# A change to a kernel

A Trainium2 kernel in raw Bass. Each change is traced through the code before it is run; then its result is given, and at the end why.

## The inputs

The reference program's inputs, by name, type and shape:

~~~text
x: float32 [32, 64, 128]
ctx_1024: float32 [32, 64, 128]
L0_xattn_W_Q: float32 [16, 128, 8]
L0_xattn_W_K: float32 [16, 128, 8]
L0_xattn_W_V: float32 [16, 128, 8]
L0_xattn_g_w: float32 [128, 128]
L0_xattn_g_b: float32 [128]
L0_xattn_out_w: float32 [128, 128]
L0_xattn_out_b: float32 [128]
L0_ffn_Wg: float32 [128, 8]
L0_ffn_bg: float32 [8]
L0_ffn_W1: float32 [8, 128, 512]
L0_ffn_b1: float32 [8, 512]
L0_ffn_W2: float32 [8, 512, 128]
L0_ffn_b2: float32 [8, 128]
~~~

## The kernel

This version passes the check below. Parts that the changes do not touch are left out, as marked.

~~~python
from contextlib import ExitStack
import numpy as np
import concourse.bass as bass
from concourse import mybir
F32 = mybir.dt.float32
BF16 = mybir.dt.bfloat16
F16 = mybir.dt.float16
I32 = mybir.dt.int32
ALU = mybir.AluOpType
ACT = mybir.ActivationFunctionType
AX = mybir.AxisListType
P = 128
BATCH, SEQ, D = 32, 64, 128
HEADS, HD = 16, 8
TOKENS = BATCH * SEQ
TILES = TOKENS // P
UNIT = 2 * P
UNITS = TOKENS // UNIT
PARTS = [(0, 4), (4, 8), (8, 12), (12, 14), (14, 16)]
EARLY_ROUTED = 12
PIECES = [0, UNIT, 2 * UNIT, 4 * UNIT, 6 * UNIT, 8 * UNIT]
PIECE_OF = [0, 1, 2, 2, 3, 3, 4, 4]
SWAPS = 3
UB = UNIT // SEQ
GROUPS = 4
GH = HEADS // GROUPS
Q = 32
QUARTER = TOKENS // 4
QT = TILES // 4
EXPERTS, HIDDEN = 8, 512
HC = HIDDEN // P
PAIRS = TILES + EXPERTS - 1
ROW = 2 * D + EXPERTS + 1
PACK = 2 * EXPERTS
EPS = 1e-5
STRIPS = 2
SW = GH * HD // STRIPS
CONST_PARTS = [("centre_all", P), ("rotary_k", 2 * SEQ), ("rotary_q", 2 * SEQ), ("head_in_group", GH), ("head_parity", STRIPS), ("eps", 1),
               ("centre", P), ("causal", SEQ), ("head_mean", HEADS), ("before", P), ("ones", P),
               ("iota", P), ("token_number", TILES), ("expert_rank", EXPERTS), ("ident", P)]
CONST_AT, _at = {}, 0
for _name, _width in CONST_PARTS:
    CONST_AT[_name] = (_at, _width)
    _at += _width
CONST_WIDTH = _at
ROTARY_FROM = CONST_AT["rotary_k"][0]
CENTRE_FROM = CONST_AT["centre"][0]
EARLY_CONSTS = CONST_AT["head_mean"][0]
BEFORE_IDENT = CONST_AT["ident"][0]
ATTN_WEIGHTS = ["q", "q_pair_swapped", "k", "k_pair_swapped", "gate", "v_transposed", "out_plain"]
WIDE = D + EXPERTS
def build(nc, x, x_t, ctx, w_attn, w_out, g_b, out_b, w_gate, b_gate, w1, b1, w2, b2, consts, out):
    stack = ExitStack()
    with stack:
        def sb(name, shape, dt=F32):
            return stack.enter_context(nc.sbuf_tensor(name, shape, dt))
        def bank(name):
            return stack.enter_context(nc.psum_tensor(name, [P, 512], F32))[:, :]
        def sem(name):
            return stack.enter_context(nc.semaphore(name))
        token_rows = nc.dram_tensor("token_rows", [TOKENS, ROW], F32, kind="Internal").ap()
        cst = sb("cst", [P, BEFORE_IDENT])
        wat = sb("wat", [P, len(ATTN_WEIGHTS), P])
        wq_centred = sb("wq_centred", [P, 2, P])
        wgv_centred = sb("wgv_centred", [P, 2, P])
        to_x1 = sb("to_x1", [P, WIDE])
        out_wide = sb("out_wide", [P, WIDE])
# ... lines 68 to 72 left out
        router_w = sb("router_w", [P, EXPERTS])
# ... lines 74 to 82 left out
        rstd = sb("rstd", [P, TILES])
        head_eps = sb("head_eps", [P, TILES])
        ctxT = sb("ctxT", [P, TOKENS])
        q_parts = sb("q_parts", [P, 2, UNIT])
        k_parts = sb("k_parts", [P, 2, UNIT])
        q_sum = [sb(f"q_sum{r}", [P, UNIT]) for r in range(2)]
        k_sum = [sb(f"k_sum{r}", [P, UNIT]) for r in range(2)]
        q_heads = [sb(f"q_heads{r}", [P, GH, UNIT]) for r in range(2)]
        strips = [sb(f"strips{r}", [P, STRIPS * (UNIT + SW)]) for r in range(2)]
        minus_half = sb("minus_half", [P, QT])
# ... lines 93 to 104 left out
        qk = [rows_flat[:, 4 * UNIT * b:4 * UNIT * b + 4 * UNIT].rearrange("p (s n) -> p s n", s=2) for b in range(SWAPS)]
# ... lines 106 to 154 left out
        score_banks = stack.enter_context(nc.psum_tensor("score_banks", [P, GROUPS, 512], F32))
        product_banks = stack.enter_context(nc.psum_tensor("product_banks", [P, 2, 512], F32))
        bank_x, bank_y = bank("bank_x"), bank("bank_y")
# ... lines 158 to 163 left out
        def const(name, *dims):
            at, width = CONST_AT[name]
            part = to_x1[:, 0:D] if name == "ident" else cst[:, at:at + width]
            if dims:
                part = part.rearrange("p (a b) -> p a b", a=dims[0])
            return part
# ... lines 170 to 176 left out
        swapped = [sem(f"swapped{b}") for b in range(SWAPS)]
# ... lines 178 to 182 left out
        wq_done, wq_copied, wgv_done, wgv_copied = map(sem, ("wq_done", "wq_copied", "wgv_done", "wgv_copied"))
        q_done, k_done, gv_done = map(sem, ("q_done", "k_done", "gv_done"))
        q_rotated, k_rotated, q_summed, k_summed = map(sem, ("q_rotated", "k_rotated", "q_summed", "k_summed"))
        qk_done, qk_copied, k_multiplied = map(sem, ("qk_done", "qk_copied", "k_multiplied"))
        qh_done, late_qh_done, values_copied, gv_copied = map(sem, ("qh_done", "late_qh_done", "values_copied", "gv_copied"))
        last_gate_projected, last_gate_copied = map(sem, ("last_gate_projected", "last_gate_copied"))
        gate_biased, gate_done = map(sem, ("gate_biased", "gate_done"))
        scores_done, sim_done, av_done = map(sem, ("scores_done", "sim_done", "av_done"))
        even_done, ret_done = map(sem, ("even_done", "ret_done"))
# ... lines 192 to 206 left out
        START = 2
# ... lines 208 to 210 left out
        def _(sp):
            x_tiles = x.rearrange("(t p) d -> p t d", p=P)
            def load_x(c):
                sp.dma_start(x_all[:, QT * c:QT * c + QT, :], x_tiles[:, QT * c:QT * c + QT, :]).then_inc(x_in[c], 16)
            def load_xT(c):
                cols = slice(PIECES[c], PIECES[c + 1])
                sp.dma_start(xT[:, cols], x_t[:, cols]).then_inc(xT_in[c], 16)
            def load_ctx(c):
                cols = slice(PIECES[c], PIECES[c + 1])
                sp.dma_start(ctxT[:, cols], ctx[:, cols]).then_inc(ctx_in[c], 16)
            def swap_pairs(m):
                b = m % SWAPS
                sp.wait_ge(qk_copied, m - 1)
                for odd in range(2):
                    sp.dma_start(qk[b][odd:P:2, 1, :], qk[b][1 - odd:P:2, 0, :]).then_inc(swapped[b], 16)
            sp.dma_start(wat[:, 0:2, :], w_attn[:, 0:2, :]).then_inc(q_w_in, 16)
            load_ctx(0)
            load_xT(0)
            load_ctx(1)
            load_xT(1)
            sp.dma_start(wat[:, 4:7, :], w_attn[:, 4:7, :]).then_inc(late_w_in, 16)
            load_x(0)
            load_xT(2)
            load_ctx(2)
            load_x(1)
            load_xT(3)
            load_ctx(3)
            load_x(2)
# ... lines 239 to 244 left out
            sp.dma_start(router_bias[:, :], b_gate.partition_broadcast(P)).then_inc(bias_in, 16)
            sp.dma_start(router_w[:, :], w_gate).then_inc(bias_in, 16)
            sp.dma_start(out_wide[:, 0:D], w_out).then_inc(bias_in, 16)
            swap_pairs(3)
            sp.dma_start(cst[:, EARLY_CONSTS:BEFORE_IDENT], consts[:, EARLY_CONSTS:BEFORE_IDENT]).then_inc(late_consts_in, 16)
            sp.dma_start(to_x1[:, 0:D], consts[:, BEFORE_IDENT:CONST_WIDTH]).then_inc(late_consts_in, 16)
            part = EXPERTS * HIDDEN // 4
            for m in range(4, UNITS):
                swap_pairs(m)
                cols = slice(part * (m - 4), part * (m - 3))
                sp.dma_start(w1_all[:, cols], w1[:, cols]).then_inc(expert_w_in, 16)
                sp.dma_start(w2_all[:, cols], w2[:, cols]).then_inc(expert_w_in, 16)
            sp.dma_start(b1_all[:, :], b1).then_inc(expert_w_in, 16)
            sp.dma_start(b2_all[:, :], b2.partition_broadcast(P)).then_inc(expert_w_in, 16)
# ... lines 259 to 266 left out
        def _(pool):
            for count in ring_counts:
                pool.sem_inc(count, START)
            for r in range(2):
                pool.memset(strips[r][:, :], 0.0).then_inc(strips_zeroed, 1)
            pool.memset(minus_half[:, :], -0.5).then_inc(halves_set, 1)
            def multiply_k(m):
                b = m % SWAPS
                pool.wait_ge(swapped[b], 32 * ((m - 2) // SWAPS + 1))
                pool.wait_ge(k_summed, m)
                pool.tensor_tensor(k_parts[:, :, :].rearrange("p s (b i) -> p s b i", b=UB),
                                   qk[b][:, :, UNIT:2 * UNIT].rearrange("p s (b i) -> p s b i", b=UB),
                                   const("rotary_k", 2).unsqueeze(2).broadcast_to([P, 2, UB, SEQ]), ALU.mult
                                   ).then_inc(k_multiplied, 1)
            def add_k(m):
                if m < 2:
                    pool.wait_ge(k_rotated, m + 1)
                else:
                    pool.wait_ge(k_multiplied, m - 1)
                    pool.wait_ge(scores_done, m - 1)
                pool.tensor_tensor(k_sum[m % 2][:, :], k_parts[:, 0, :], k_parts[:, 1, :], ALU.add).then_inc(k_summed, 1)
            def add_q(m):
                pool.wait_ge(q_rotated, m + 1)
                if m >= 2:
                    pool.wait_ge(qh_done, m - 1)
                pool.tensor_tensor(q_sum[m % 2][:, :], q_parts[:, 0, :], q_parts[:, 1, :], ALU.add).then_inc(q_summed, 1)
            def add_gate_bias(m):
                if m == 0:
                    pool.wait_ge(gate_bias_in, 16)
                if m < UNITS - 1:
                    pool.wait_ge(gv_copied, m + 1)
                else:
                    pool.wait_ge(last_gate_copied, 1)
                pool.tensor_tensor(gate[:, 2 * m:2 * m + 2, :], gate[:, 2 * m:2 * m + 2, :],
                                   gate_bias[:, :].unsqueeze(1).broadcast_to([P, 2, D]), ALU.add).then_inc(gate_biased, 1)
            def roots(c):
                tiles = slice(QT * c, QT * c + QT)
                pool.wait_ge(var_done, c + 1)
                pool.tensor_scalar(var_eps[:, tiles], mean_var[:, tiles, 1], EPS, None, ALU.add).then_inc(var_eps_done, 1)
                pool.wait_ge(var_eps_done, c + 1)
                pool.wait_ge(halves_set, 1)
                pool.tensor_tensor(rstd[:, tiles], var_eps[:, tiles], minus_half[:, :], ALU.pow).then_inc(rstd_done, 1)
            def add_out_bias(c):
                pool.wait_ge(xT_in[c + 1], 16)
                pool.wait_ge(out_bias_in, 16)
                cols = slice(QUARTER * c, QUARTER * c + QUARTER)
                pool.tensor_scalar(xT_plus_b[:, cols], xT[:, cols], out_bias[:, 0:1], None, ALU.add
                                   ).then_inc(late_xb_done, 1)
            def square(g):
                cols = slice(QUARTER * g, QUARTER * g + QUARTER)
                pool.wait_ge(ret_done, 2 * g + 2)
                pool.tensor_tensor(squares[:, cols], retT[:, cols], retT[:, cols], ALU.mult).then_inc(squared, 1)
            def scale_gate(g):
                first, end = PARTS[g]
                pool.wait_ge(hrstd_done, g + 1)
                pool.wait_ge(gate_done, end // 2)
                pool.tensor_tensor(gate_rstd[:, first:end, :].rearrange("p t (h d) -> p t h d", d=HD),
                                   gate[:, first:end, :].rearrange("p t (h d) -> p t h d", d=HD),
                                   head_rstd[:, first:end, :].unsqueeze(3).broadcast_to([P, end - first, HEADS, HD]),
                                   ALU.mult).then_inc(gate_rstd_done, 1)
            def normalise2(g):
                pool.wait_ge(rstd2_done, g + 1)
                for t in range(*PARTS[g]):
                    last = pool.tensor_scalar(rows[:, t, 0:D], rows[:, t, D:2 * D], rstd2[:, t:t + 1], shift2[:, t:t + 1],
                                              ALU.mult, ALU.add)
                last.then_inc(xn2_done, 1)
# ... lines 333 to 335 left out
            add_q(1)
            roots(0)
            for m in range(UNITS - 2):
                multiply_k(m + 2)
                add_k(m + 2)
                add_q(m + 2)
                if m % 2 == 0:
                    roots(m // 2 + 1)
                if m == 0:
                    add_gate_bias(0)
                add_gate_bias(m + 1)
                if m in (3, 5):
                    square((m - 3) // 2)
            add_gate_bias(UNITS - 1)
            add_out_bias(2)
            square(2)
            add_out_bias(3)
            for g in range(4):
                scale_gate(g)
            for g in range(len(PARTS)):
                normalise2(g)
            last_row = pool.to_reg(TOKENS - 1)
            pool.wait_ge(indices_done, 1)
# ... lines 359 to 372 left out
        def _(act):
# ... lines 374 to 380 left out
            head_parity = const("head_parity")
            def split_q(m, planes):
                act.wait_ge(q_summed, m + 1)
                if m >= 2:
                    act.wait_ge(scores_done, m - 1)
                for g in planes:
                    last = nc.scalar.activation(q_heads[m % 2][:, g, :], q_sum[m % 2][:, :], ACT.Copy,
                                                scale=head_mask[:, g:g + 1])
                if GH - 1 in planes or m == 0:
                    last.then_inc(qh_done, 1)
            def copy_values(m):
                if m < 2:
                    act.wait_ge(strips_zeroed, 2)
                else:
                    act.wait_ge(av_done, 2 * (m - 1))
                act.wait_ge(gv_done, m + 1)
                into = strips[m % 2][:, :].rearrange("k (s w) -> k s w", s=STRIPS)[:, :, 0:UNIT]
                return nc.scalar.activation(
                    into.rearrange("k s (r f) -> k s r f", f=Q)[:, :, :, 0:SW],
                    bank_y[:, UNIT:2 * UNIT].rearrange("k (r s f) -> k s r f", s=STRIPS, f=SW), ACT.Copy
                    ).then_inc(values_copied, 1)
            def copy_gate(m, bank):
                act.wait_ge(rstd_done, m // 2 + 1)
                for j in range(2):
                    tile = 2 * m + j
                    last = nc.scalar.activation(gate[:, tile, :], bank[:, P * j:P * j + P], ACT.Copy,
                                                scale=rstd[:, tile:tile + 1])
                return last
            def close_gate(m):
                act.wait_ge(gate_biased, m + 1)
                nc.scalar.activation(gate[:, 2 * m:2 * m + 2, :], gate[:, 2 * m:2 * m + 2, :], ACT.Silu).then_inc(gate_done, 1)
            def copy_qk(m):
                act.wait_ge(qk_done, m - 1)
                if m - SWAPS >= 2:
                    act.wait_ge(k_multiplied, m - SWAPS - 1)
                    act.wait_ge(q_rotated, m - SWAPS + 1)
                nc.scalar.activation(qk[m % SWAPS][:, 0, :], bank_x, ACT.Copy).then_inc(qk_copied, 1)
            def even_heads(m):
                act.wait_ge(av_done, 2 * m + 2)
                if m >= 1:
                    act.wait_ge(ret_done, m)
                nc.scalar.activation(ret_sum[:, :].rearrange("p (b n) -> p b n", b=2), product_banks[:, :, 0:P],
                                     ACT.Copy, scale=head_parity[:, 0:1]).then_inc(even_done, 1)
            def square_unit(m):
                cols = slice(UNIT * m, UNIT * m + UNIT)
                act.wait_ge(ret_done, m + 1)
                nc.scalar.activation(squares[:, cols], retT[:, cols], ACT.Square).then_inc(last_squared, 1)
            def head_roots(g):
                act.wait_ge(hvar_done, max(g + 1, 2))
                act.wait_ge(floors_done, 1)
                for t in range(*PARTS[g]):
                    last = nc.scalar.activation(head_std[:, t, :], var_banks[g][:, HEADS * t:HEADS * t + HEADS], ACT.Sqrt,
                                                bias=head_eps[:, t:t + 1])
                last.then_inc(hstd_done, 1)
            def copy_x1(u):
                act.wait_ge(proj_done, u + 1)
                nc.scalar.activation(rows[:, 2 * u:2 * u + 2, D:2 * D + EXPERTS],
                                     x1_banks[u % 3].rearrange("p (j d) -> p j d", d=WIDE), ACT.Copy).then_inc(x1_done, 1)
            def roots2(g):
                first, end = PARTS[g]
# ... lines 441 to 446 left out
            act.wait_ge(rotary_in, 16)
            split_q(0, range(GH // 2))
            act.wait_ge(wgv_done, 1)
            nc.scalar.activation(wgv_centred[:, :, :], bank_x[:, 0:UNIT].rearrange("p (s f) -> p s f", s=2), ACT.Copy
                                 ).then_inc(wgv_copied, 1)
            split_q(1, range(GH - 1))
            copy_values(0)
            copy_qk(2)
            split_q(1, range(GH - 1, GH))
            copy_gate(0, bank_y).then_inc(gv_copied, 1)
            for m in range(UNITS - 1):
                if m >= 1:
                    split_q(m + 1, range(GH // 2))
                    even_heads(m - 1)
                    split_q(m + 1, range(GH // 2, GH - 1))
                if m + 3 < UNITS:
                    copy_qk(m + 3)
                if m >= 1:
                    split_q(m + 1, range(GH - 1, GH))
                if m < UNITS - 2:
                    copy_values(m + 1)
                    copy_gate(m + 1, bank_y).then_inc(gv_copied, 1)
                else:
                    copy_values(m + 1)
                    nc.scalar.activation(out_wide[:, D:WIDE], bank_y[:, 0:EXPERTS], ACT.Copy).then_inc(gv_copied, 1)
                if m == UNITS - 3:
                    act.wait_ge(last_gate_projected, 1)
                    copy_gate(UNITS - 1, bank_x)
                    nc.scalar.activation(to_x1[:, D:WIDE], bank_x[:, UNIT:UNIT + EXPERTS], ACT.Copy
                                         ).then_inc(last_gate_copied, 1)
                close_gate(m)
            close_gate(UNITS - 1)
            nc.scalar.activation(unused[:, 1:2], warm[:, 0:1], ACT.Sqrt)
            head_roots(0)
            even_heads(UNITS - 2)
            head_roots(1)
            square_unit(UNITS - 2)
            head_roots(2)
            even_heads(UNITS - 1)
            square_unit(UNITS - 1)
            act.wait_ge(late_consts_in, 32)
            nc.scalar.activation(before_ones[:, 0, :], const("before"), ACT.Copy).then_inc(converted, 1)
            head_roots(3)
            head_roots(4)
# ... lines 491 to 520 left out
        def _(dve):
# ... lines 522 to 529 left out
            def statistics(first, end):
                c = first // QT
                dve.wait_ge(x_in[c], 16)
                for t in range(first, end):
                    last = nc.vector.bn_stats(stats[:, t, :], x_all[:, t, :])
                chain(last)
                for t in range(first, end):
                    last = nc.vector.bn_aggr(mean_var[:, t, :], stats[:, t, :])
                if end == QT * c + QT:
                    last.then_inc(var_done, 1)
            def head_floor():
                dve.wait_ge(var_done, 4)
                nc.vector.tensor_scalar(head_eps[:, :], mean_var[:, :, 1], EPS, EPS, ALU.add, ALU.mult).then_inc(floors_done, 1)
            def add_out_bias(first, end):
                cols = slice(UNIT * first, UNIT * end)
                dve.wait_ge(out_bias_in, 16)
                for c in range(3):
                    dve.wait_ge(xT_in[c], 16)
                nc.vector.tensor_scalar(xT_plus_b[:, cols], xT[:, cols], out_bias[:, 0:1], None, ALU.add).then_inc(xb_done, 1)
            rotary = [const(f"rotary_{x}", 2).unsqueeze(2).broadcast_to([P, 2, UB, SEQ]) for x in "qk"]
            head_mask = const("head_in_group")
            head_parity = const("head_parity")
            def rotate(parts, bank, table):
                return nc.vector.tensor_tensor(
                    parts[:, :, :].rearrange("p s (b i) -> p s b i", b=UB),
                    bank[:, :].rearrange("p (s b i) -> p s b i", s=2, b=UB), table, ALU.mult)
            def rotate_k(m):
                dve.wait_ge(k_done, m + 1)
                dve.wait_ge(k_summed, m)
                rotate(k_parts, (bank_x, product_banks[:, 0, :])[m], rotary[1]).then_inc(k_rotated, 1)
            def rotate_q(m):
                if m < 2:
                    dve.wait_ge(q_done, m + 1)
                dve.wait_ge(q_summed, m)
                if m < 2:
                    rotate(q_parts, (bank_y, product_banks[:, 1, :])[m], rotary[0]).then_inc(q_rotated, 1)
                else:
                    dve.wait_ge(swapped[m % SWAPS], 32 * ((m - 2) // SWAPS + 1))
                    nc.vector.tensor_tensor(q_parts[:, :, :].rearrange("p s (b i) -> p s b i", b=UB),
                                            qk[m % SWAPS][:, :, 0:UNIT].rearrange("p s (b i) -> p s b i", b=UB),
                                            rotary[0], ALU.mult).then_inc(q_rotated, 1)
            def mask_scores(m, j):
                dve.wait_ge(scores_done, m + 1)
                if m >= 1:
                    dve.wait_ge(av_done, 2 * (m - 1) + j + 1)
                nc.vector.tensor_tensor(
                    sim[j][:, :, :].rearrange("p r (g i) -> p r g i", i=SEQ),
                    score_banks[:, :, UNIT * j:UNIT * j + UNIT].rearrange("p r (g i) -> p r g i", i=SEQ),
                    const("causal").unsqueeze(1).unsqueeze(1).broadcast_to([P, GROUPS, GH, SEQ]), ALU.mult
                    ).then_inc(sim_done, 1)
# ... lines 580 to 597 left out
            dve.wait_ge(causal_in, 16)
            for m in range(UNITS - 1):
                mask_scores(m, 0)
                if m == 1:
                    rotate_q(2)
                if m >= 1:
                    odd_heads(m - 1)
                mask_scores(m, 1)
                if m == 0:
                    statistics(QT, 2 * QT)
                if 1 <= m < UNITS - 2:
                    rotate_q(m + 2)
                if 1 <= m < 5:
                    statistics(2 * QT + 2 * (m - 1), 2 * QT + 2 * m)
            head_floor()
# ... lines 613 to 817 left out
        def _(pe):
            mm = nc.tensor.matmul
            ident = const("ident")
            def keep_warm(n, where=bank_y):
                for _ in range(n):
                    mm(where, warm[:, 0:P], warm[:, :], start=True, stop=True)
            def project_q(m, where):
                pe.wait_ge(xT_in[PIECE_OF[m]], 16)
                for s in range(2):
                    last = mm(where[:, s * UNIT:s * UNIT + UNIT], wq_centred[:, s, :], xT[:, m * UNIT:m * UNIT + UNIT],
                              start=True, stop=True)
                last.then_inc(q_done, 1)
            def project_k(m, where):
                pe.wait_ge(ctx_in[PIECE_OF[m]], 16)
                for s in range(2):
                    last = mm(where[:, s * UNIT:s * UNIT + UNIT], wat[:, 2 + s, :], ctxT[:, m * UNIT:m * UNIT + UNIT],
                              start=True, stop=True)
                last.then_inc(k_done, 1)
            def project_qk(m):
                pe.wait_ge(xT_in[PIECE_OF[m]], 16)
                pe.wait_ge(ctx_in[PIECE_OF[m]], 16)
                if m == 2:
                    pe.wait_ge(wgv_copied, 1)
                else:
                    pe.wait_ge(qk_copied, m - 2)
                mm(bank_x[:, 0:UNIT], wq_centred[:, 0, :], xT[:, m * UNIT:m * UNIT + UNIT], start=True, stop=True)
                mm(bank_x[:, UNIT:2 * UNIT], wat[:, 2, :], ctxT[:, m * UNIT:m * UNIT + UNIT], start=True, stop=True
                   ).then_inc(qk_done, 1)
            def project_gate(m, where):
                pe.wait_ge(xT_in[PIECE_OF[m]], 16)
                for j in range(2):
                    tile = 2 * m + j
                    last = mm(where[:, P * j:P * j + P], xT[:, P * tile:P * tile + P], wgv_centred[:, 0, :],
                              start=True, stop=True)
                return last
            def project_values(m, where):
                pe.wait_ge(ctx_in[PIECE_OF[m]], 16)
                for j in range(2):
                    tile = 2 * m + j
                    last = mm(where[:, UNIT + P * j:UNIT + P * j + P], ctxT[:, P * tile:P * tile + P], wgv_centred[:, 1, :],
                              start=True, stop=True)
                return last
            def scores(m):
                pe.wait_ge(qh_done, m + 1)
                pe.wait_ge(k_summed, m + 1)
                if m == 0:
                    pe.wait_ge(late_qh_done, 1)
                else:
                    pe.wait_ge(sim_done, 2 * m)
                for j in range(2):
                    for b in range(2):
                        keys = slice(P * j + SEQ * b, P * j + SEQ * b + SEQ)
                        queries = slice(P * b + SEQ * j, P * b + SEQ * j + SEQ)
                        for r in range(GROUPS):
                            rows_of = slice(Q * r, Q * r + Q)
                            last = mm(score_banks[SEQ * b:SEQ * b + SEQ, r, UNIT * j:UNIT * j + UNIT],
                                      k_sum[m % 2][rows_of, keys], q_heads[m % 2][rows_of, :, queries],
                                      start=True, stop=True)
                last.then_inc(scores_done, 1)
            def products(m, j):
                if j == 0:
                    pe.wait_ge(values_copied, m + 1)
                    if m >= 1:
                        pe.wait_ge(ret_done, m)
                pe.wait_ge(sim_done, 2 * m + j + 1)
                heads = GH // STRIPS
                for s in range(STRIPS):
                    for r in range(GROUPS):
                        for b in range(2):
                            keys = slice(SEQ * b, SEQ * b + SEQ)
                            at = UNIT * s + P * j + Q * r
                            out_of = product_banks[Q * r:Q * r + Q, b, 0:heads * P].rearrange(
                                "p (g j i) -> p g j i", g=heads, j=2)[:, :, j, :]
                            last = mm(out_of, strips[m % 2][keys, at:at + Q],
                                      sim[j][keys, r, heads * SEQ * s:heads * SEQ * s + heads * SEQ],
                                      start=(s == 0), stop=(s == STRIPS - 1))
                last.then_inc(av_done, 1)
            def head_variances(g):
                if g < 3:
                    pe.wait_ge(squared, g + 1)
                else:
                    pe.wait_ge(last_squared, g - 2)
                if g == 4:
                    pe.wait_ge(hstd_done, g)
                if g == 0:
                    pe.wait_ge(last_gate_copied, 1)
                if g == 2:
                    pe.wait_ge(gv_copied, UNITS)
                for t in range(*PARTS[g]):
                    last = mm(var_banks[g][:, HEADS * t:HEADS * t + HEADS], squares[:, P * t:P * t + P], const("head_mean"),
                              start=True, stop=True)
                last.then_inc(hvar_done, 1)
# ... lines 910 to 923 left out
            def start_x1(u):
                if u < 4:
                    pe.wait_ge(xb_done, u // 2 + 1)
                else:
                    pe.wait_ge(late_xb_done, u // 2 - 1)
                if u >= 3:
                    pe.wait_ge(x1_done, u - 2)
                for j in range(2):
                    tile = 2 * u + j
                    mm(x1_banks[u % 3][:, WIDE * j:WIDE * j + WIDE], xT_plus_b[:, P * tile:P * tile + P], to_x1[:, :],
                       start=(j == 0), stop=False)
# ... lines 935 to 945 left out
            mm(score_banks[:, 1, 0:UNIT].rearrange("p (s f) -> p s f", s=2), const("centre_all"), wat[:, 0:2, :],
               start=True, stop=True).then_inc(wq_done, 1)
            keep_warm(1)
            pe.wait_ge(k_w_in, 16)
            project_k(0, bank_x)
            pe.wait_ge(wq_copied, 1)
            project_q(0, bank_y)
            project_k(1, product_banks[:, 0, :])
            project_q(1, product_banks[:, 1, :])
            pe.wait_ge(late_w_in, 16)
            pe.wait_ge(causal_in, 16)
            pe.wait_ge(k_rotated, 1)
            mm(bank_x[:, 0:P], const("centre_all"), wat[:, 4, :], start=True, stop=True)
            mm(bank_x[:, P:UNIT], wat[:, 5, :], const("centre"), start=True, stop=True).then_inc(wgv_done, 1)
            for m in range(UNITS):
                scores(m)
                if m == 0:
                    pe.wait_ge(wgv_copied, 1)
                    pe.wait_ge(q_rotated, 1)
                    project_gate(0, bank_y)
                    project_values(0, bank_y).then_inc(gv_done, 1)
                    project_qk(2)
                else:
                    products(m - 1, 1)
                if m + 3 < UNITS:
                    project_qk(m + 3)
                if m + 1 < UNITS:
                    pe.wait_ge(gv_copied, m + 1)
                    if m + 2 < UNITS:
                        project_gate(m + 1, bank_y)
                    else:
                        pe.wait_ge(last_gate_copied, 1)
                        mm(bank_y[:, 0:EXPERTS], wat[:, 6, :], to_x1[:, D:WIDE], start=True, stop=True)
                    project_values(m + 1, bank_y).then_inc(gv_done, 1)
                if m == UNITS - 3:
                    pe.wait_ge(qk_copied, UNITS - 2)
                    project_gate(UNITS - 1, bank_x)
                    pe.wait_ge(bias_in, 48)
                    pe.wait_ge(late_consts_in, 32)
                    mm(bank_x[:, UNIT:UNIT + EXPERTS], const("centre_all"), router_w[:, :], start=True, stop=True
                       ).then_inc(last_gate_projected, 1)
                products(m, 0)
                if m == UNITS - 2:
                    head_variances(0)
                    head_variances(1)
                if m == UNITS - 1:
                    head_variances(2)
            products(UNITS - 1, 1)
            pe.wait_ge(sim_done, 2 * UNITS)
            start_x1(0)
            start_x1(1)
            turn(0)
            head_variances(3)
# ... lines 999 to 1074 left out
def constants():
# ... lines 1076 to 1092 left out
    q_tables = [(cos * scale).T[pair] * up, (sin * scale).T[pair] * up * sign]
    k_tables = [(cos / scale).T[pair] * down, (sin / scale).T[pair] * down * sign]
    mean_of_head = np.where(head[:, None] == np.arange(HEADS)[None, :], 1.0 / HD, 0.0)
    full = {
        "ident": np.eye(P),
        "rotary_q": np.concatenate(q_tables, axis=1),
        "rotary_k": np.concatenate(k_tables, axis=1),
        "causal": (p % SEQ)[:, None] <= pos[None, :],
        "head_in_group": (head % GH)[:, None] == np.arange(GH)[None, :],
        "head_parity": (head % STRIPS)[:, None] == np.arange(STRIPS)[None, :],
# ... lines 1103 to 1108 left out
        "iota": np.tile(p, (P, 1)),
        "token_number": P * np.arange(TILES)[None, :] + p[:, None],
        "expert_rank": np.tile(EXPERTS - np.arange(EXPERTS), (P, 1)),
# ... lines 1112 to 1114 left out
        at, width = CONST_AT[name]
        out[:, at:at + width] = full[name]
    return out
def kernel(x, ctx_1024, L0_xattn_W_Q, L0_xattn_W_K, L0_xattn_W_V, L0_xattn_g_w, L0_xattn_g_b, L0_xattn_out_w,
# ... lines 1119 to 1121 left out
    def per_head(w):
        return np.asarray(w).transpose(1, 0, 2).reshape(D, D)
# ... lines 1124 to 1145 left out
    for name, a in arrays.items():
        ins[f"in_{name}"] = np.ascontiguousarray(a)
        args.append(nc.dram_tensor(f"in_{name}", a.shape, mybir.dt.from_np(a.dtype), kind="ExternalInput").ap())
    out = nc.dram_tensor("out", (TOKENS, D), F32, kind="ExternalOutput").ap()
# ... lines 1150 to 1153 left out
~~~

## The check

Each version is built for the chip and then run in the instruction-level simulator with its race detector on. The run must end, and the outputs must be finite and agree with the reference within bounds. A version can fail by a data race, a semaphore race, a deadlock, NaN or inf, wrong values, a read of memory that it has not written, or a refusal by the build. The simulator fills memory that was never written with NaN and refuses most reads of bytes that still belong to an earlier tile. The race detector takes semaphore waits and drains, with what follows from them, as order. Queue order serves between TensorE's matmuls and transposes, except in the row-tile case below; on another engine it does not order a compute instruction's write after an earlier compute instruction's read, whatever the distance. It also counts as data races, when nothing orders them, two engines on one PSUM bank and 32-partition quadrant, reads included; two matmuls from different row tiles of one tiling mode into one bank and quadrant; and two Pool instructions in which different Q7 cores both read or both write the same 16 partitions, the cores being counted from each operand's start partition. A wait on an engine's compute instruction covers its earlier compute instructions. Most reads of SBUF or PSUM bytes last written under another tensor's name are refused, padding included.

## Change 1, to the kernel above

~~~diff
--- before.py
+++ after.py
@@ -35,7 +35,7 @@
 EPS = 1e-5
 STRIPS = 2
 SW = GH * HD // STRIPS
-CONST_PARTS = [("centre_all", P), ("rotary_k", 2 * SEQ), ("rotary_q", 2 * SEQ), ("head_in_group", GH), ("head_parity", STRIPS), ("eps", 1),
+CONST_PARTS = [("centre_all", P), ("rotary", 4 * SEQ), ("head_in_group", GH), ("head_parity", STRIPS), ("eps", 1),
                ("centre", P), ("causal", SEQ), ("head_mean", HEADS), ("before", P), ("ones", P),
                ("iota", P), ("token_number", TILES), ("expert_rank", EXPERTS), ("ident", P)]
 CONST_AT, _at = {}, 0
@@ -43,7 +43,7 @@
     CONST_AT[_name] = (_at, _width)
     _at += _width
 CONST_WIDTH = _at
-ROTARY_FROM = CONST_AT["rotary_k"][0]
+ROTARY_FROM = CONST_AT["rotary"][0]
 CENTRE_FROM = CONST_AT["centre"][0]
 EARLY_CONSTS = CONST_AT["head_mean"][0]
 BEFORE_IDENT = CONST_AT["ident"][0]
@@ -83,10 +83,10 @@
         rstd = sb("rstd", [P, TILES])
         head_eps = sb("head_eps", [P, TILES])
         ctxT = sb("ctxT", [P, TOKENS])
-        q_parts = sb("q_parts", [P, 2, UNIT])
-        k_parts = sb("k_parts", [P, 2, UNIT])
-        q_sum = [sb(f"q_sum{r}", [P, UNIT]) for r in range(2)]
-        k_sum = [sb(f"k_sum{r}", [P, UNIT]) for r in range(2)]
+        qk_parts = sb("qk_parts", [P, 2, 2 * UNIT])
+        q_parts, k_parts = qk_parts[:, :, 0:UNIT], qk_parts[:, :, UNIT:2 * UNIT]
+        qk_sum = [sb(f"qk_sum{r}", [P, 2 * UNIT]) for r in range(2)]
+        q_sum, k_sum = [s[:, 0:UNIT] for s in qk_sum], [s[:, UNIT:2 * UNIT] for s in qk_sum]
         q_heads = [sb(f"q_heads{r}", [P, GH, UNIT]) for r in range(2)]
         strips = [sb(f"strips{r}", [P, STRIPS * (UNIT + SW)]) for r in range(2)]
         minus_half = sb("minus_half", [P, QT])
@@ -183,9 +183,10 @@
         wq_done, wq_copied, wgv_done, wgv_copied = map(sem, ("wq_done", "wq_copied", "wgv_done", "wgv_copied"))
         q_done, k_done, gv_done = map(sem, ("q_done", "k_done", "gv_done"))
         q_rotated, k_rotated, q_summed, k_summed = map(sem, ("q_rotated", "k_rotated", "q_summed", "k_summed"))
-        qk_done, qk_copied, k_multiplied = map(sem, ("qk_done", "qk_copied", "k_multiplied"))
+        qk_done, qk_copied = map(sem, ("qk_done", "qk_copied"))
         qh_done, late_qh_done, values_copied, gv_copied = map(sem, ("qh_done", "late_qh_done", "values_copied", "gv_copied"))
-        last_gate_projected, last_gate_copied = map(sem, ("last_gate_projected", "last_gate_copied"))
+        w_route_done, w_route_copied, out_route_done, out_route_copied = map(
+            sem, ("w_route_done", "w_route_copied", "out_route_done", "out_route_copied"))
         gate_biased, gate_done = map(sem, ("gate_biased", "gate_done"))
         scores_done, sim_done, av_done = map(sem, ("scores_done", "sim_done", "av_done"))
         even_done, ret_done = map(sem, ("even_done", "ret_done"))
@@ -229,9 +230,9 @@
             load_ctx(1)
             load_xT(1)
             sp.dma_start(wat[:, 4:7, :], w_attn[:, 4:7, :]).then_inc(late_w_in, 16)
-            load_x(0)
             load_xT(2)
             load_ctx(2)
+            load_x(0)
             load_x(1)
             load_xT(3)
             load_ctx(3)
@@ -248,10 +249,11 @@
             swap_pairs(3)
             sp.dma_start(cst[:, EARLY_CONSTS:BEFORE_IDENT], consts[:, EARLY_CONSTS:BEFORE_IDENT]).then_inc(late_consts_in, 16)
             sp.dma_start(to_x1[:, 0:D], consts[:, BEFORE_IDENT:CONST_WIDTH]).then_inc(late_consts_in, 16)
-            part = EXPERTS * HIDDEN // 4
             for m in range(4, UNITS):
                 swap_pairs(m)
-                cols = slice(part * (m - 4), part * (m - 3))
+            part = EXPERTS * HIDDEN // 4
+            for c in range(4):
+                cols = slice(part * c, part * c + part)
                 sp.dma_start(w1_all[:, cols], w1[:, cols]).then_inc(expert_w_in, 16)
                 sp.dma_start(w2_all[:, cols], w2[:, cols]).then_inc(expert_w_in, 16)
             sp.dma_start(b1_all[:, :], b1).then_inc(expert_w_in, 16)
@@ -270,33 +272,21 @@
             for r in range(2):
                 pool.memset(strips[r][:, :], 0.0).then_inc(strips_zeroed, 1)
             pool.memset(minus_half[:, :], -0.5).then_inc(halves_set, 1)
-            def multiply_k(m):
-                b = m % SWAPS
-                pool.wait_ge(swapped[b], 32 * ((m - 2) // SWAPS + 1))
-                pool.wait_ge(k_summed, m)
-                pool.tensor_tensor(k_parts[:, :, :].rearrange("p s (b i) -> p s b i", b=UB),
-                                   qk[b][:, :, UNIT:2 * UNIT].rearrange("p s (b i) -> p s b i", b=UB),
-                                   const("rotary_k", 2).unsqueeze(2).broadcast_to([P, 2, UB, SEQ]), ALU.mult
-                                   ).then_inc(k_multiplied, 1)
             def add_k(m):
-                if m < 2:
-                    pool.wait_ge(k_rotated, m + 1)
-                else:
-                    pool.wait_ge(k_multiplied, m - 1)
-                    pool.wait_ge(scores_done, m - 1)
-                pool.tensor_tensor(k_sum[m % 2][:, :], k_parts[:, 0, :], k_parts[:, 1, :], ALU.add).then_inc(k_summed, 1)
+                pool.wait_ge(k_rotated, m + 1)
+                pool.tensor_tensor(k_sum[m][:, :], k_parts[:, 0, :], k_parts[:, 1, :], ALU.add).then_inc(k_summed, 1)
             def add_q(m):
                 pool.wait_ge(q_rotated, m + 1)
-                if m >= 2:
-                    pool.wait_ge(qh_done, m - 1)
-                pool.tensor_tensor(q_sum[m % 2][:, :], q_parts[:, 0, :], q_parts[:, 1, :], ALU.add).then_inc(q_summed, 1)
+                pool.tensor_tensor(q_sum[m][:, :], q_parts[:, 0, :], q_parts[:, 1, :], ALU.add).then_inc(q_summed, 1)
+            def add_qk(m):
+                pool.wait_ge(q_rotated, m + 1)
+                pool.wait_ge(qh_done, m - 1)
+                pool.wait_ge(scores_done, m - 1)
+                pool.tensor_tensor(qk_sum[m % 2][:, :], qk_parts[:, 0, :], qk_parts[:, 1, :], ALU.add).then_inc(q_summed, 1)
             def add_gate_bias(m):
                 if m == 0:
                     pool.wait_ge(gate_bias_in, 16)
-                if m < UNITS - 1:
-                    pool.wait_ge(gv_copied, m + 1)
-                else:
-                    pool.wait_ge(last_gate_copied, 1)
+                pool.wait_ge(gv_copied, m + 1)
                 pool.tensor_tensor(gate[:, 2 * m:2 * m + 2, :], gate[:, 2 * m:2 * m + 2, :],
                                    gate_bias[:, :].unsqueeze(1).broadcast_to([P, 2, D]), ALU.add).then_inc(gate_biased, 1)
             def roots(c):
@@ -336,22 +326,22 @@
             add_q(1)
             roots(0)
             for m in range(UNITS - 2):
-                multiply_k(m + 2)
-                add_k(m + 2)
-                add_q(m + 2)
-                if m % 2 == 0:
-                    roots(m // 2 + 1)
-                if m == 0:
-                    add_gate_bias(0)
-                add_gate_bias(m + 1)
-                if m in (3, 5):
-                    square((m - 3) // 2)
+                if m >= 1:
+                    add_gate_bias(m - 1)
+                if m in (1, 3, 5):
+                    roots((m + 1) // 2)
+                add_qk(m + 2)
+            for m in range(UNITS - 3, UNITS - 1):
+                add_gate_bias(m)
+            square(0)
+            square(1)
             add_gate_bias(UNITS - 1)
+            square(2)
             add_out_bias(2)
-            square(2)
-            add_out_bias(3)
             for g in range(4):
                 scale_gate(g)
+                if g == 0:
+                    add_out_bias(3)
             for g in range(len(PARTS)):
                 normalise2(g)
             last_row = pool.to_reg(TOKENS - 1)
@@ -388,7 +378,7 @@
                                                 scale=head_mask[:, g:g + 1])
                 if GH - 1 in planes or m == 0:
                     last.then_inc(qh_done, 1)
-            def copy_values(m):
+            def copy_values(m, bank):
                 if m < 2:
                     act.wait_ge(strips_zeroed, 2)
                 else:
@@ -397,7 +387,7 @@
                 into = strips[m % 2][:, :].rearrange("k (s w) -> k s w", s=STRIPS)[:, :, 0:UNIT]
                 return nc.scalar.activation(
                     into.rearrange("k s (r f) -> k s r f", f=Q)[:, :, :, 0:SW],
-                    bank_y[:, UNIT:2 * UNIT].rearrange("k (r s f) -> k s r f", s=STRIPS, f=SW), ACT.Copy
+                    bank[:, UNIT:2 * UNIT].rearrange("k (r s f) -> k s r f", s=STRIPS, f=SW), ACT.Copy
                     ).then_inc(values_copied, 1)
             def copy_gate(m, bank):
                 act.wait_ge(rstd_done, m // 2 + 1)
@@ -412,7 +402,6 @@
             def copy_qk(m):
                 act.wait_ge(qk_done, m - 1)
                 if m - SWAPS >= 2:
-                    act.wait_ge(k_multiplied, m - SWAPS - 1)
                     act.wait_ge(q_rotated, m - SWAPS + 1)
                 nc.scalar.activation(qk[m % SWAPS][:, 0, :], bank_x, ACT.Copy).then_inc(qk_copied, 1)
             def even_heads(m):
@@ -447,38 +436,47 @@
             act.wait_ge(rotary_in, 16)
             split_q(0, range(GH // 2))
             act.wait_ge(wgv_done, 1)
-            nc.scalar.activation(wgv_centred[:, :, :], bank_x[:, 0:UNIT].rearrange("p (s f) -> p s f", s=2), ACT.Copy
+            nc.scalar.activation(wgv_centred[:, :, :], bank_y[:, 0:UNIT].rearrange("p (s f) -> p s f", s=2), ACT.Copy
                                  ).then_inc(wgv_copied, 1)
+            copy_qk(2)
             split_q(1, range(GH - 1))
-            copy_values(0)
-            copy_qk(2)
+            copy_values(0, bank_y)
             split_q(1, range(GH - 1, GH))
+            copy_qk(3)
             copy_gate(0, bank_y).then_inc(gv_copied, 1)
-            for m in range(UNITS - 1):
-                if m >= 1:
-                    split_q(m + 1, range(GH // 2))
-                    even_heads(m - 1)
-                    split_q(m + 1, range(GH // 2, GH - 1))
+            for m in range(1, UNITS - 1):
+                split_q(m + 1, range(GH // 2))
+                if m == UNITS - 3:
+                    act.wait_ge(w_route_done, 1)
+                    act.wait_ge(av_done, 2 * m)
+                    nc.scalar.activation(to_x1[:, D:WIDE], product_banks[:, 0, UNIT:UNIT + EXPERTS], ACT.Copy
+                                         ).then_inc(w_route_copied, 1)
+                if m == UNITS - 2:
+                    act.wait_ge(out_route_done, 1)
+                    act.wait_ge(av_done, 2 * m)
+                    nc.scalar.activation(out_wide[:, D:WIDE], product_banks[:, 0, UNIT:UNIT + EXPERTS], ACT.Copy
+                                         ).then_inc(out_route_copied, 1)
+                even_heads(m - 1)
+                if m <= UNITS - 3:
+                    copy_values(m, bank_y)
+                else:
+                    copy_values(UNITS - 1, bank_y)
+                split_q(m + 1, range(GH // 2, GH))
                 if m + 3 < UNITS:
                     copy_qk(m + 3)
-                if m >= 1:
-                    split_q(m + 1, range(GH - 1, GH))
-                if m < UNITS - 2:
-                    copy_values(m + 1)
-                    copy_gate(m + 1, bank_y).then_inc(gv_copied, 1)
+                if m <= UNITS - 3:
+                    copy_gate(m, bank_y).then_inc(gv_copied, 1)
                 else:
-                    copy_values(m + 1)
-                    nc.scalar.activation(out_wide[:, D:WIDE], bank_y[:, 0:EXPERTS], ACT.Copy).then_inc(gv_copied, 1)
+                    copy_gate(UNITS - 1, bank_y).then_inc(gv_copied, 1)
                 if m == UNITS - 3:
-                    act.wait_ge(last_gate_projected, 1)
-                    copy_gate(UNITS - 1, bank_x)
-                    nc.scalar.activation(to_x1[:, D:WIDE], bank_x[:, UNIT:UNIT + EXPERTS], ACT.Copy
-                                         ).then_inc(last_gate_copied, 1)
-                close_gate(m)
+                    copy_values(UNITS - 2, bank_x)
+                    copy_gate(UNITS - 2, bank_x).then_inc(gv_copied, 1)
+                close_gate(m - 1)
+            close_gate(UNITS - 2)
+            even_heads(UNITS - 2)
             close_gate(UNITS - 1)
             nc.scalar.activation(unused[:, 1:2], warm[:, 0:1], ACT.Sqrt)
             head_roots(0)
-            even_heads(UNITS - 2)
             head_roots(1)
             square_unit(UNITS - 2)
             head_roots(2)
@@ -546,7 +544,7 @@
                 for c in range(3):
                     dve.wait_ge(xT_in[c], 16)
                 nc.vector.tensor_scalar(xT_plus_b[:, cols], xT[:, cols], out_bias[:, 0:1], None, ALU.add).then_inc(xb_done, 1)
-            rotary = [const(f"rotary_{x}", 2).unsqueeze(2).broadcast_to([P, 2, UB, SEQ]) for x in "qk"]
+            rotary = [const("rotary", 2)[:, :, at:at + SEQ].unsqueeze(2).broadcast_to([P, 2, UB, SEQ]) for at in (0, SEQ)]
             head_mask = const("head_in_group")
             head_parity = const("head_parity")
             def rotate(parts, bank, table):
@@ -556,18 +554,19 @@
             def rotate_k(m):
                 dve.wait_ge(k_done, m + 1)
                 dve.wait_ge(k_summed, m)
-                rotate(k_parts, (bank_x, product_banks[:, 0, :])[m], rotary[1]).then_inc(k_rotated, 1)
+                rotate(k_parts, (bank_y, product_banks[:, 0, :])[m], rotary[1]).then_inc(k_rotated, 1)
             def rotate_q(m):
-                if m < 2:
-                    dve.wait_ge(q_done, m + 1)
+                dve.wait_ge(q_done, m + 1)
                 dve.wait_ge(q_summed, m)
-                if m < 2:
-                    rotate(q_parts, (bank_y, product_banks[:, 1, :])[m], rotary[0]).then_inc(q_rotated, 1)
-                else:
-                    dve.wait_ge(swapped[m % SWAPS], 32 * ((m - 2) // SWAPS + 1))
-                    nc.vector.tensor_tensor(q_parts[:, :, :].rearrange("p s (b i) -> p s b i", b=UB),
-                                            qk[m % SWAPS][:, :, 0:UNIT].rearrange("p s (b i) -> p s b i", b=UB),
-                                            rotary[0], ALU.mult).then_inc(q_rotated, 1)
+                rotate(q_parts, (bank_x, product_banks[:, 1, :])[m], rotary[0]).then_inc(q_rotated, 1)
+            def rotate_qk(m):
+                dve.wait_ge(q_summed, m)
+                dve.wait_ge(k_summed, 2)
+                dve.wait_ge(swapped[m % SWAPS], 32 * ((m - 2) // SWAPS + 1))
+                nc.vector.tensor_tensor(qk_parts[:, :, :].rearrange("p s (n b i) -> p (s n) b i", n=2, b=UB),
+                                        qk[m % SWAPS][:, :, :].rearrange("p s (n b i) -> p (s n) b i", n=2, b=UB),
+                                        const("rotary", 4).unsqueeze(2).broadcast_to([P, 4, UB, SEQ]), ALU.mult
+                                        ).then_inc(q_rotated, 1)
             def mask_scores(m, j):
                 dve.wait_ge(scores_done, m + 1)
                 if m >= 1:
@@ -598,15 +597,13 @@
             dve.wait_ge(causal_in, 16)
             for m in range(UNITS - 1):
                 mask_scores(m, 0)
-                if m == 1:
-                    rotate_q(2)
                 if m >= 1:
                     odd_heads(m - 1)
                 mask_scores(m, 1)
                 if m == 0:
                     statistics(QT, 2 * QT)
-                if 1 <= m < UNITS - 2:
-                    rotate_q(m + 2)
+                if m < UNITS - 2:
+                    rotate_qk(m + 2)
                 if 1 <= m < 5:
                     statistics(2 * QT + 2 * (m - 1), 2 * QT + 2 * m)
             head_floor()
@@ -837,7 +834,7 @@
                 pe.wait_ge(xT_in[PIECE_OF[m]], 16)
                 pe.wait_ge(ctx_in[PIECE_OF[m]], 16)
                 if m == 2:
-                    pe.wait_ge(wgv_copied, 1)
+                    pe.wait_ge(q_rotated, 1)
                 else:
                     pe.wait_ge(qk_copied, m - 2)
                 mm(bank_x[:, 0:UNIT], wq_centred[:, 0, :], xT[:, m * UNIT:m * UNIT + UNIT], start=True, stop=True)
@@ -859,7 +856,8 @@
                 return last
             def scores(m):
                 pe.wait_ge(qh_done, m + 1)
-                pe.wait_ge(k_summed, m + 1)
+                pe.wait_ge(k_summed, min(m, 1) + 1)
+                pe.wait_ge(q_summed, m + 1)
                 if m == 0:
                     pe.wait_ge(late_qh_done, 1)
                 else:
@@ -900,7 +898,7 @@
                 if g == 4:
                     pe.wait_ge(hstd_done, g)
                 if g == 0:
-                    pe.wait_ge(last_gate_copied, 1)
+                    pe.wait_ge(gv_copied, UNITS - 1)
                 if g == 2:
                     pe.wait_ge(gv_copied, UNITS)
                 for t in range(*PARTS[g]):
@@ -947,51 +945,57 @@
                start=True, stop=True).then_inc(wq_done, 1)
             keep_warm(1)
             pe.wait_ge(k_w_in, 16)
-            project_k(0, bank_x)
+            project_k(0, bank_y)
             pe.wait_ge(wq_copied, 1)
-            project_q(0, bank_y)
+            project_q(0, bank_x)
             project_k(1, product_banks[:, 0, :])
             project_q(1, product_banks[:, 1, :])
             pe.wait_ge(late_w_in, 16)
             pe.wait_ge(causal_in, 16)
             pe.wait_ge(k_rotated, 1)
-            mm(bank_x[:, 0:P], const("centre_all"), wat[:, 4, :], start=True, stop=True)
-            mm(bank_x[:, P:UNIT], wat[:, 5, :], const("centre"), start=True, stop=True).then_inc(wgv_done, 1)
+            mm(bank_y[:, 0:P], const("centre_all"), wat[:, 4, :], start=True, stop=True)
+            mm(bank_y[:, P:UNIT], wat[:, 5, :], const("centre"), start=True, stop=True).then_inc(wgv_done, 1)
+            def project_gv(m, bank):
+                project_gate(m, bank)
+                project_values(m, bank).then_inc(gv_done, 1)
+            project_qk(2)
             for m in range(UNITS):
                 scores(m)
                 if m == 0:
                     pe.wait_ge(wgv_copied, 1)
-                    pe.wait_ge(q_rotated, 1)
-                    project_gate(0, bank_y)
-                    project_values(0, bank_y).then_inc(gv_done, 1)
-                    project_qk(2)
                 else:
                     products(m - 1, 1)
+                if m < UNITS - 2:
+                    pe.wait_ge(gv_copied, m)
+                    project_gv(m, bank_y)
                 if m + 3 < UNITS:
                     project_qk(m + 3)
-                if m + 1 < UNITS:
-                    pe.wait_ge(gv_copied, m + 1)
-                    if m + 2 < UNITS:
-                        project_gate(m + 1, bank_y)
-                    else:
-                        pe.wait_ge(last_gate_copied, 1)
-                        mm(bank_y[:, 0:EXPERTS], wat[:, 6, :], to_x1[:, D:WIDE], start=True, stop=True)
-                    project_values(m + 1, bank_y).then_inc(gv_done, 1)
                 if m == UNITS - 3:
                     pe.wait_ge(qk_copied, UNITS - 2)
-                    project_gate(UNITS - 1, bank_x)
+                    project_gv(UNITS - 2, bank_x)
+                if m == UNITS - 2:
+                    pe.wait_ge(gv_copied, UNITS - 2)
+                    project_gv(UNITS - 1, bank_y)
+                if m == UNITS - 4:
+                    pe.wait_ge(ret_done, m)
                     pe.wait_ge(bias_in, 48)
                     pe.wait_ge(late_consts_in, 32)
-                    mm(bank_x[:, UNIT:UNIT + EXPERTS], const("centre_all"), router_w[:, :], start=True, stop=True
-                       ).then_inc(last_gate_projected, 1)
-                products(m, 0)
-                if m == UNITS - 2:
+                    mm(product_banks[:, 0, UNIT:UNIT + EXPERTS], const("centre_all"), router_w[:, :], start=True, stop=True
+                       ).then_inc(w_route_done, 1)
+                if m == UNITS - 3:
+                    pe.wait_ge(ret_done, m)
+                    pe.wait_ge(w_route_copied, 1)
+                    mm(product_banks[:, 0, UNIT:UNIT + EXPERTS], wat[:, 6, :], to_x1[:, D:WIDE], start=True, stop=True
+                       ).then_inc(out_route_done, 1)
+                if m == UNITS - 1:
                     head_variances(0)
                     head_variances(1)
+                products(m, 0)
                 if m == UNITS - 1:
                     head_variances(2)
             products(UNITS - 1, 1)
             pe.wait_ge(sim_done, 2 * UNITS)
+            pe.wait_ge(out_route_copied, 1)
             start_x1(0)
             start_x1(1)
             turn(0)
@@ -1095,8 +1099,7 @@
     mean_of_head = np.where(head[:, None] == np.arange(HEADS)[None, :], 1.0 / HD, 0.0)
     full = {
         "ident": np.eye(P),
-        "rotary_q": np.concatenate(q_tables, axis=1),
-        "rotary_k": np.concatenate(k_tables, axis=1),
+        "rotary": np.concatenate([q_tables[0], k_tables[0], q_tables[1], k_tables[1]], axis=1),
         "causal": (p % SEQ)[:, None] <= pos[None, :],
         "head_in_group": (head % GH)[:, None] == np.arange(GH)[None, :],
         "head_parity": (head % STRIPS)[:, None] == np.arange(STRIPS)[None, :],
~~~

### Trace

1. Hunks in order.
- `rotary_k` and `rotary_q` become one `("rotary", 4 * SEQ)`; `ROTARY_FROM` follows.
- `qk_parts` [P,2,512] and `qk_sum[r]` [P,512] replace the separate q and k buffers, which become slices.
- Semaphores `k_multiplied`, `last_gate_projected`, `last_gate_copied` go; four route semaphores come.
- SP: `load_x(0)` moves later; expert loads follow `swap_pairs(7)`.
- Pool: `multiply_k` goes; `add_qk` handles m>=2; gate biases, roots, squares and out biases are reordered.
- ACT: `copy_values` takes a bank; the loop runs 1..6; route copies read `product_banks[:, 0, 256:264]`.
- DVE: `rotate_qk` replaces the m>=2 part of `rotate_q`; units 0's bank_x and bank_y swap.
- PE: `project_qk(2)` moves before the loop; gate and values of unit m are projected in trip m; route matmuls use product bank 0; head variances 0 and 1 move.

2. Are shapes and tables right? `const("rotary", 4)` is [P,4,64], broadcast to [P,4,4,64]. `qk_parts` viewed as `p (s n) b i` has s step 512 and n step 256, so s and n merge. Order is q0,k0,q1,k1, matching `np.concatenate([q_tables[0], k_tables[0], q_tables[1], k_tables[1]])`. For units 0 and 1, `const("rotary", 2)[:, :, at:at + SEQ]` gives q0,q1 at 0 and k0,k1 at 64. All operands are SBUF with at most three free dims. The table agrees.

3. Does `rotate_qk(2)` overwrite parts still being read? It waits `q_summed` 2 and `k_summed` 2, after `add_q(1)` and `add_k(1)`. For m=5 it waits `q_summed` 5, which is `add_qk(4)`. Those waits close the reuse.

4. Does `add_qk(m)` overwrite `qk_sum[m % 2]` early? Readers of unit m-2 are `split_q` (`qh_done` m-1), scores (`scores_done` m-1) and, for unit 0, `late_planes`, whose body is left out. `scores(0)` waits `late_qh_done`, so `scores_done` 1 covers it. `scores(m)` waits `q_summed` m+1, covering k for m>=2; units 0 and 1 use `k_summed` 1 and 2. Both halves are ordered.

5. Can `copy_qk` lose its `k_multiplied` wait? `copy_qk(5)` overwrites qk[2]; its only compute reader is now `rotate_qk(2)`, the third `q_rotated`. The wait is `q_rotated, 5 - 3 + 1` = 3. The DMA reading plane 0 precedes that through `swapped[2]` at 32. For unit 7, `swapped[1]` needs 64 after units 4 and 7. Full counts are waited, as the Trainium skill's DMA page demands, and swap 7 cannot start before `rotate_qk(4)`. The ring stays sound.

6. Early banks. `project_k(0)` writes bank_y and `project_q(0)` bank_x. The wgv matmuls in bank_y follow `k_rotated` 1; `project_qk(2)` in bank_x waits `q_rotated` 1. ACT copies wgv from bank_y, and PE waits `wgv_copied` before `project_gv(0, bank_y)`. No engine meets another there.

7. First trips for deadlock. PE: project_qk(2), scores(0), gv(0), project_qk(3) needing `qk_copied` 1, products(0,0). ACT: wgv copy, copy_qk(2), three planes of q1, values 0, last plane, copy_qk(3), gate 0. Each ACT wait is met by an earlier PE item. `copy_gate(0)` needs `rstd_done` 1 from `roots(0)`, issued before Pool's loop. DVE trip 0 ends with `rotate_qk(2)`, needing the swap of unit 2; that SP call is left out, but `copy_qk(2)` precedes anything dependent on it. ACT trip 1 needs `q_summed` 3, then `av_done` 2 from products(0,1), which PE issues in trip 1 before gv(1). It advances.

8. Middle trip, m=4. PE: scores(4), products(3,1), gv(4) after `gv_copied` 4, project_qk(7) after `qk_copied` 5, then the route matmul after `ret_done` 4. `ret_done` 4 needs odd_heads(3) and even_heads(3), the latter needing `av_done` 8 from products(3,1), already issued. `late_consts_in` follows only swap_pairs(3) on SP. Pool trip 3 gives `rstd_done` 3 for copy_gate(4), needing `var_done` 3 from DVE trip 2. No cycle.

9. Does the route matmul harm product bank 0? Products use columns 0:256, the route 256:264. Its `start=True` clears bits over the bank, but products(3,1) has closed both strips and products(4,0) starts anew. The PSUM page says that clearing leaves data in place, so later products do not erase the route columns.

10. Does ACT's route read collide? At m=5 it waits `w_route_done` 1 and `av_done` 10, after products(4,1). PE's next write there waits `ret_done` 5 and `w_route_copied` 1. DVE's odd_heads(4) is left out; printed `even_heads` writes ret_sum, increments `even_done` and waits `ret_done`, so odd_heads follows it by design, and the route copy precedes even_heads(4) on ACT. At m=6, `av_done` 12 follows products(5,1), and products(6,0) waits `ret_done` 6. The visible chain keeps the accesses apart.

11. Last trips. PE m=5: gv(5) in bank_y, then `qk_copied` 6 and gv(6) in bank_x; ACT copies values 5, gate 5, values 6, gate 6, giving `gv_copied` 7. Gate 6 needs `rstd_done` 4 from Pool trip 5, whose `var_done` 4 comes from DVE trip 4. PE m=6: gv(7) waits `gv_copied` 6, so bank_y is free. `copy_values(7)` waits `av_done` 12, so strips[1] is free; `copy_values(6)` waits 10 for strips[0]. PE m=7 has `qh_done` 8 and `q_summed` 8 available.

12. Gates and tail. Pool covers bias 0..4 in the loop, then 5, 6, 7; ACT closes 0..5 in the loop, then 6 and 7. close_gate(5) needs only add_qk(7), met by DVE trip 5. head_variances(0) waits `gv_copied` 7, past both bank_x reads; group 2 waits 8, past bank_y. `var_banks` is left out, but the removed wait guarded bank_x's last read and 7 guards its new one. Squares 0 and 1 need `ret_done` 2 and 4. Moving even_heads(6) earlier needs `av_done` 14, issued before those variances. `square_unit(6)` still follows head_roots(1).

13. Are route results ready? `to_x1[:, D:WIDE]` is covered by `w_route_copied` before PE reads it, and `out_route_copied` precedes project_out. Expert increments still total ten. Both close.

14. Weighing: no fault appears in printed lines. The riskiest access is ACT's read of product bank 0 beside products and odd_heads, closed by `act.wait_ge(av_done, 2 * m)` with `ret_done` on PE and placement before `even_heads(m - 1)`. What remains is hidden lines naming removed semaphores or old buffers. The forecast is a pass.

Verdict before the run: it passes the check (chance of passing: 82 in 100).

### Result

The version passed the check. It also gave the right result on a Trainium2 chip.

## Why change 1 passed

A near version failed with a data race:

~~~text
PsumBankConflict: PSUM bank conflict (core 0): Activation READ(product_banks) and the earlier PE WRITE(product_banks) both use PSUM bank 4, partitions 0-31, and nothing orders them: the earlier instruction is PE instruction #301 and engine Activation is only synchronized with PE instructions through #260.
Prior Instruction I-3401 :  PE Matmult out=[dt.float32@product_banks_set+64:[[1024, 32], [128, 2], [1, 64]]] in=[dt.float32@sim1_set+128:[[1024, 64], [1, 128]], dt.float32@strips0_set+384:[[544, 64], [1, 32]]] start_tensor_calc=False stop_tensor_calc=True tile_size=(64, 32) tile_position=(0, 0) 
[cut]
~~~

From that version to this one:

~~~diff
--- before.py
+++ after.py
@@ -449,8 +449,10 @@
                 if m == UNITS - 3:
                     act.wait_ge(w_route_done, 1)
+                    act.wait_ge(av_done, 2 * m)
                     nc.scalar.activation(to_x1[:, D:WIDE], product_banks[:, 0, UNIT:UNIT + EXPERTS], ACT.Copy
                                          ).then_inc(w_route_copied, 1)
                 if m == UNITS - 2:
                     act.wait_ge(out_route_done, 1)
+                    act.wait_ge(av_done, 2 * m)
                     nc.scalar.activation(out_wide[:, D:WIDE], product_banks[:, 0, UNIT:UNIT + EXPERTS], ACT.Copy
                                          ).then_inc(out_route_copied, 1)
~~~

The weakest place is ACT's read of `product_banks[:, 0, UNIT:UNIT + EXPERTS]`. `w_route_done` comes from a matmul that PE issues before `products(4, 0)`, and `products(4, 1)` follows in the next trip. These write columns 0:256 of the same bank, beside the route's 256:264. The route semaphore says nothing about those later writes. `act.wait_ge(av_done, 2 * m)` at m = 5 asks for 10, which `products(4, 1)` gives. At m = 6 it asks for 12, which `products(5, 1)` gives.

Lacking both waits, the near version raced: Activation READ against PE #301, synchronized only through #260. The writer's `sim1`, `strips0`, column 384 (256 + 128 + 0) and start False mean j = 1, even m, s = 1, r = 0. With m = 5's read that is likely `products(4, 1)` against the `to_x1` copy.

Afterwards PE's next write waits `w_route_copied` 1, and `products(6, 0)` waits `ret_done` 6. That `ret_done` follows ACT's copy through `even_heads(5)` rests on `odd_heads`, which is left out.

The deciding rule, bank and quadrant rather than address, stands in the message, the check and the PSUM page of the Trainium skill. That page reports real collisions; no chip run of the near version is shown.

The trace in hindsight. The forecast was right. Step 10 decided it: `av_done` 10 and 12 close the two route reads, and the near version's message shows the first of them in its unguarded form. Step 9 treats only bits and columns, which alone would not have sufficed.

Step 12 is false at "close_gate(5) needs only add_qk(7)": it waits `gate_biased` 6, and `add_gate_bias(5)` also waits `gv_copied` 6, which `copy_gate(5)` gives in ACT trip 5, the trip before the one that holds `close_gate(5)`.

Three smaller slips changed nothing. Step 1's "projected in trip m" fails for units 6 and 7, which are projected in trips 5 and 6. Step 2's "All operands are SBUF" holds for `rotate_qk` only, since `rotate_k` and `rotate_q` read PSUM banks. Step 7's "Each ACT wait is met by an earlier PE item" overlooks `q_summed` 2 and `strips_zeroed` 2, which Pool gives.

The other counts recompute: `swapped[1]` 64, `var_done` 3 and 4, `gv_copied` 7 and 8, ten expert increments.

Steps 4, 7, 8, 10, 12 and 13 rested on left-out lines (`late_planes`, the first swap call, `odd_heads`, `var_banks`, `project_out`). The result settles the doubt over hidden uses of removed names.

To carry over. When a small matmul result is parked in spare columns of a PSUM bank that other matmuls keep writing, check that its reader waits for every later PE write to the same bank and quadrant issued before the next PE wait on the reader, not only for its own producer.
